# A change to a kernel

A Trainium2 kernel in raw Bass for eight cores. Each change is traced through the code before it is run; then its result is given, and at the end why.

## The inputs

From the reference program:

~~~python
kernel_name = 'mk_cond_seq_d2_seqx_r4_e12c2b'
~~~

The reference program's inputs, by name, type and shape, before any split over the cores:

~~~text
x: float32 [8, 512, 288]
cond_1152: float32 [8, 288]
L0_cond_W_qkv: float32 [288, 864]
L0_cond_b_qkv: float32 [864]
L0_cond_W_proj: float32 [288, 288]
L0_cond_b_proj: float32 [288]
L0_cond_W_fc1: float32 [288, 1152]
L0_cond_b_fc1: float32 [1152]
L0_cond_W_fc2: float32 [1152, 288]
L0_cond_b_fc2: float32 [288]
L0_cond_W_ada: float32 [288, 1728]
L0_cond_b_ada: float32 [1728]
L1_cond_ln1_w: float32 [288]
L1_cond_ln1_b: float32 [288]
L1_cond_wq: float32 [288, 288]
L1_cond_wk: float32 [288, 288]
L1_cond_wv: float32 [288, 288]
L1_cond_wo: float32 [288, 288]
L1_cond_wo_b: float32 [288]
L1_cond_ln2_w: float32 [288]
L1_cond_ln2_b: float32 [288]
L1_cond_fc1_w: float32 [288, 1152]
L1_cond_fc1_b: float32 [1152]
L1_cond_fc2_w: float32 [1152, 288]
L1_cond_fc2_b: float32 [288]
L1_cond_ada_w: float32 [288, 1728]
L1_cond_ada_b: float32 [1728]
~~~

## The kernel

This version passes the check below. Parts that the changes do not touch are left out, as marked.

~~~python
import numpy as np
import concourse.bass as bass
from concourse import mybir
from contextlib import ExitStack
F32 = mybir.dt.float32
F32R = mybir.dt.float32r
ALU = mybir.AluOpType
ACT = mybir.ActivationFunctionType
AX = mybir.AxisListType
CORES, LAYERS = 8, 2
TOK, C, HEADS = 512, 288, 16
HD = C // HEADS
FF = 4 * C
P = 128
TT = TOK // P
# ... lines 16 to 22 stand in the diff
HP = HEADS // 2
SIDE = 64
# ... lines 25 to 29 left out
QK_UNITS = (((0, 0, 6), (0, 6, 6)), ((0, 12, 4), (1, 12, 4)), ((1, 0, 6), (1, 6, 6)))
# ... lines 31 to 33 left out
GROUP = 4
GROUPS = HEADS // GROUP
# ... lines 36 to 38 left out
PER_GROUP = 2 * GROUP
NS = 2 * GROUPS * PER_GROUP
AHEAD = 13
BLOCKS = NS // GROUP
MX_RING = 4
W_RING = 3
SCALE = float(HD) ** -0.5
EPS = (1e-6, 1e-5)
(W_QKV0, W_QKV1, W_QKV_TAIL, W_PROJ, W_PROJ_TAIL, W_FC1_0, W_FC1_1, W_FC1_TAIL,
 W_FC2_0, W_FC2_1, W_FC2_2) = range(11)
CHUNKS = 11
TAILS = (W_QKV_TAIL, W_PROJ_TAIL, W_FC1_TAIL)
GATED = {W_PROJ: 0, W_PROJ_TAIL: 0, W_FC2_0: 1, W_FC2_1: 1, W_FC2_2: 1}
# ... lines 52 to 55 left out
    which, first, _ = QK_UNITS[unit][tile]
    return which, first // 2 + lp
def stack_of(which, p):
# ... lines 59 to 164 stand in the diff
    for t in range(-AHEAD, NS):
        if t >= 0:
# ... lines 167 to 176 left out
    for n in range(BLOCKS):
        at[GROUP * n + 5 if n < BLOCKS - 1 else NS].append(("pv", layer, n))
        if n % 2:
            end = GROUP * n + 6 if n < BLOCKS - 1 else NS
            at[end].append(("o_out", layer, n // 2))
            at[end + 1].append(("ot", layer, n // 2))
            at[end + 2].append(("o_norm", layer, n // 2))
# ... lines 184 to 195 stand in the diff
WIDE_BANKS = (6, 7, 0, 1, 2, 3, 4)
BANK = {}
def bank_units():
    had = [0] * NBANK
    turn = {}
    def add(ring, *unit):
# ... lines 202 to 224 left out
        elif s[0] in ("qk", "sel", "v", "proj", "fc1", "fc2", "ot", "mx", "ada_row", "ada_t", "ada_gate"):
            add(lin, *s)
bank_units()
def two_layers(nc, x_in, cond, mask_in, ident_in, W, out):
    ctx = ExitStack()
    with ctx:
        def sb(name, shape, dt=F32):
            return ctx.enter_context(nc.sbuf_tensor(name, list(shape), dt))
        def sem(name):
            return ctx.enter_context(nc.semaphore(name))
        def sems(name, count):
            return [sem(f"{name}{n}") for n in range(count)]
# ... lines 237 to 244 left out
        qk_lo = sb("qk_lo", (P, QK_RING, 2, HALF), F32R)
        sel = sb("sel", (P, 2, 2, 3, P), F32R)
# ... lines 247 to 259 stand in the diff
        veps = sb("veps", (P, 2, HT))
        rstd = sb("rstd", (P, 2, HT))
# ... lines 262 to 268 stand in the diff
        ada_bufs = [a.rearrange("p (k n) -> p k n", k=3)
                    for a in (probs_flat[:, 0:6 * C], probs_flat[:, 6 * C:12 * C], uf[:, 0:6 * C])]
        def ada_buf(layer, pair):
# ... lines 272 to 278 stand in the diff
        ln_wb = sb("ln_wb", (P, 4, 3))
# ... lines 280 to 282 left out
        bank_done, bank_free = sems("bank_done", NBANK), sems("bank_free", NBANK)
        const_in, lomask_in, cond_in, x_in_sem, ln_in = sem("const_in"), sem("lomask_in"), sem("cond_in"), sems("x_in", 2), sem("ln_in")
        zeroed, v_ones, sel_step, sel_set, qk_ones = sem("zeroed"), sem("v_ones"), sem("sel_step"), sem("sel_set"), sem("qk_ones")
        cond_exp, cond_step, ada_in, b2_in = sem("cond_exp"), sem("cond_step"), sems("ada_in", 3), sem("b2_in")
        ada_step, gate_ready = sem("ada_step"), sem("gate_ready")
# ... lines 288 to 300 stand in the diff
                eng.wait_ge(s, value)
        def bank_to_fill(eng, *unit):
            b, n = BANK[unit]
            wait(eng, bank_free[b], n)
            return ps_bank[b], bank_done[b]
        def bank_filled(eng, *unit):
            b, n = BANK[unit]
            eng.wait_ge(bank_done[b], n + 1)
            return ps_bank[b], bank_free[b]
        def taken_out(eng, *unit):
            b, n = BANK[unit]
            eng.wait_ge(bank_free[b], n + 1)
        def qk_use(layer, h, u):
            units = [s for s in STEPS if s[0] == "qk"]
            return units.index(("qk", layer, h, u))
        def qk_unit_before(n):
            return [s for s in STEPS if s[0] == "qk"][n][1:]
# ... lines 318 to 324 stand in the diff
            return NS // PER_PAIR * layer + m
        def pv_read(eng, layer, n):
            if n % 2 == 0:
                eng.wait_ge(pv_half, BLOCKS // 2 * layer + n // 2 + 1)
# ... lines 329 to 366 left out
        def qkv_over(eng):
            for tt in range(TT):
                taken_out(eng, "v", 0, tt)
# ... lines 370 to 375 stand in the diff
            sp.wait_ge(zeroed, 1)
            sp.dma_start(csil[:, 0, 0:2], cond[0, 0:2 * P].rearrange("(k p) -> p k", p=P), allow_slow_non_contiguous=True).then_inc(cond_in, 16)
            sp.dma_start(csil[0:TAIL, 0, 2:3], cond[0, 2 * P:C].rearrange("(p o) -> p o", o=1)).then_inc(cond_in, 16)
# ... lines 379 to 405 left out
            for step in STEPS:
# ... lines 407 to 432 left out
                elif kind == "x2" and args[0] == LAYERS - 1:
                    tt = args[1]
                    taken_out(sp, "fc2", LAYERS - 1, tt)
                    sp.dma_start(out[0, P * tt:P * (tt + 1), :], x[:, tt, :]).then_inc(stored, 16)
            sp.wait_ge(stored, 16 * TT)
        @block.tensor
        def _(pe):
            mm, tr = nc.tensor.matmul, nc.tensor.transpose
            pairs = [(0, 0), (1, 1), (2, 0), (3, 1), (0, 2), (1, 3)]
            def split_products(ps, left, right):
                for i, (a, w) in enumerate(pairs):
# ... lines 444 to 451 stand in the diff
                def __init__(self, tile, cols):
                    self.tile, self.cols, self.acts = tile, cols, False
                def __call__(self, k):
                    return self.tile[0:P if k < 4 else KT_TAIL, k, self.cols]
            def transposes(src, main, tail):
                ps, done = bank_to_fill(pe, *main)
                for f in range(2):
                    for i in range(HT):
                        last = tr(ps[:, HALF * f + P * i:HALF * f + P * (i + 1)], src[:, i, P * f:P * (f + 1)], ident[:, :])
# ... lines 461 to 467 stand in the diff
                kind, args = step[0], step[1:]
# ... lines 469 to 482 left out
                elif kind == "ada_gate":
# ... lines 484 to 488 left out
                    for k in range(3):
                        rows = P if k < 2 else TAIL + 1
                        last = mm(ps[:, 0:C], csil_bc[0:rows, k, :], buf[0:rows, k, b0:b0 + C], start=(k == 0), stop=(k == 2))
                    last.then_inc(done, 1)
                elif kind == "ada_t":
                    layer, pair = args
                    n = 32 * len(ADA_ROWS[pair])
                    taken_out(pe, "ada_row", layer, pair)
# ... lines 497 to 503 stand in the diff
                    transposes(xn, ("tr_main",) + args, ("tr_tail",) + args)
                elif kind == "qk":
                    layer, h, u = args
                    pe.wait_ge(lo_done[0], 2 * (2 * layer + h + 1))
                    weights_ready(pe, layer, W_QKV_TAIL)
                    ps, done = bank_to_fill(pe, *step)
# ... lines 510 to 516 stand in the diff
                    u, both = STACKS[e]
# ... lines 518 to 520 left out
                    ps, done = bank_to_fill(pe, *step)
                    for b, (tile, lp) in enumerate(both):
# ... lines 523 to 525 left out
                        last = mm(half, sel[:, which, 1, lp, :], qk_lo[:, r, tile, :], start=False, stop=True)
                    last.then_inc(done, 1)
                elif kind == "v":
                    layer, tt = args
# ... lines 530 to 536 stand in the diff
                    h, p, qt, i = s // 32, s // 4 % HP, s // 2 % 2, s % 2
# ... lines 538 to 566 left out
                elif kind == "pv":
# ... lines 568 to 584 left out
                    last.then_inc(bank_done[PV_BANK] if kk else pv_half, 1)
                elif kind == "ot":
                    layer, g = args
                    taken_out(pe, "pv", layer, g)
                    ps, done = bank_to_fill(pe, *step)
                    for i in range(HT):
                        last = tr(ps[:, P * i:P * (i + 1)], o_sb[:, P * i:P * (i + 1)], ident[:, :])
# ... lines 592 to 598 stand in the diff
                    taken_out(pe, "tro_main", layer, tt // HT)
# ... lines 600 to 606 stand in the diff
                    pe.wait_ge(lo_done[1], 2 * (2 * layer + h + 1))
                    weights_ready(pe, layer, W_FC1_TAIL)
# ... lines 609 to 615 stand in the diff
                    H, i = 2 * layer + tt // HT, tt % HT
                    weights_ready(pe, layer, W_FC2_2)
                    ps, done = bank_to_fill(pe, *step)
                    for c in range(3):
                        if c == 1:
                            pe.wait_ge(hid_lo_pool, H + 1)
# ... lines 622 to 629 left out
        def _(act):
            fn = nc.scalar.activation
            gelu = (ACT.Gelu_apprx_tanh, ACT.Gelu)
            for step in STEPS:
                kind, args = step[0], step[1:]
                if kind == "ada_c":
                    act.wait_ge(cond_in, 32)
                    fn(csil[:, 1, :], csil[:, 0, :], ACT.Exp, scale=-1.0).then_inc(cond_exp, 1)
                elif kind == "ada_row":
                    layer, pair = args
                    n = 32 * len(ADA_ROWS[pair])
                    if (layer, pair) != (0, 0):
                        bank_filled(act, "ada_t", *((layer, pair - 1) if pair else (layer - 1, 2)))
# ... lines 643 to 651 stand in the diff
                    fn(gate[:, layer, ch // 3, :], ps[:, 0:C], ACT.Copy).then_inc(free, 1)
                elif kind == "w_split" and layer_start(*args):
                    layer, chunk = args
                    act.wait_ge(*chunk_in(layer, chunk))
                    fn(w_qkv[:, chunk, :], stage(layer, chunk)[:, 0:3 * C], ACT.Copy).then_inc(w_high, 1)
                elif kind == "mod":
                    n, layer, h = args
                    before = ln_before(n, layer, h)
                    if before:
                        act.wait_ge(lo_done[before[0]], 2 * (2 * before[1] + before[2] + 1))
                    if (n, layer, h) == (1, 0, 0):
                        bank_filled(act, "ada_t", 1, 2)
                    if layer == 0:
                        for pair in range(n, 2 * n + 1):
                            taken_out(act, "ada_t", 0, pair)
# ... lines 667 to 676 stand in the diff
                       scale=mod_a[0:r, layer, n, 2:3], bias=mod_b[0:r, layer, n, 2:3]).then_inc(free, 1)
# ... lines 678 to 732 left out
                elif kind == "o_out":
                    layer, g = args
                    G = 2 * GROUPS * layer + g
                    ps, free = bank_filled(act, "pv", layer, g)
                    if G:
                        bank_filled(act, "ot", *divmod(G - 1, 2 * GROUPS))
                    fn(o_sb[:, :], ps[:, 0:HALF], ACT.Copy).then_inc(free, 1)
# ... lines 740 to 768 stand in the diff
            v.memset(csil[:, :, :], 0.0).then_inc(zeroed, 1)
            v.memset(ln_wb[:, :, :], 0.0).then_inc(zeroed, 1)
# ... lines 771 to 810 stand in the diff
                    dve.wait_ge(cond_exp, 1)
                    v.tensor_scalar(csil[:, 2, :], csil[:, 1, :], 1.0, None, ALU.add).then_inc(cond_step, 1)
# ... lines 813 to 815 left out
                    v.tensor_tensor(csil[:, 3, :], csil[:, 0, :], csil[:, 1, :], ALU.mult).then_inc(cond_step, 1)
# ... lines 817 to 842 left out
                elif kind == "w_split" and args[1] in TAILS:
# ... lines 844 to 853 left out
                        qkv_over(dve)
# ... lines 855 to 861 stand in the diff
                        v.memset(dst[3 * TAIL:KT_TAIL, 4, 0:cols].bitcast(F32), 0.0)
                    v.tensor_copy(dst[0:rows, 4, 0:cols], raw).then_inc(w_tail_step, 1)
                    dve.wait_ge(w_tail_step, 4 * layer + (1, 3, 4)[TAILS.index(chunk)])
# ... lines 865 to 891 stand in the diff
                    rows = HD * QK_UNITS[u][0][2]
                    ps, free = bank_filled(dve, "qk", layer, h, u)
                    dve.wait_ge(qkh_done, n + 1)
                    v.tensor_tensor(qk_lo[0:rows, n % QK_RING, :, :].rearrange("p b n -> p (b n)"), ps[0:rows, :],
                                    qk_hi[0:rows, n % QK_RING, :, :].rearrange("p b n -> p (b n)").bitcast(F32),
                                    ALU.subtract).then_inc(free, 1)
# ... lines 898 to 922 left out
                elif kind == "o_norm":
# ... lines 924 to 929 left out
                    v.reciprocal(osum[:, :, :, :], o[:, :, :, HD:HD + 1]).then_inc(osum_done, 1)
                    dve.wait_ge(osum_done, G + 1)
                    if gg == 0 and G:
                        bank_filled(dve, "tro_tail", *divmod(G // GROUPS - 1, 2))
# ... lines 934 to 953 stand in the diff
                    if kind == "x2":
                        dve.wait_ge(gb_done, 2 * layer + tt // HT + 1)
                    ps, free = bank_filled(dve, "proj" if kind == "x1" else "fc2", layer, tt)
# ... lines 957 to 975 stand in the diff
            g.memset(qk_hi[:, :, :, :].bitcast(F32), 1.0)
# ... lines 977 to 987 left out
            for step in STEPS:
# ... lines 989 to 995 left out
                elif kind == "w_split" and args[1] not in TAILS:
# ... lines 997 to 1012 left out
                    elif chunk == W_PROJ:
                        raw = raw[:, 0:2 * C].rearrange("p (f n) -> p f n", n=C)
                        high, low = w_proj[:, 0:2, :], w_proj[:, 2:4, :]
                    else:
                        dst, cols = (w_qkv, 3 * C) if chunk in (W_QKV0, W_QKV1) else (w_fc1, FF)
                        k = chunk in (W_QKV1, W_FC1_1)
# ... lines 1019 to 1025 stand in the diff
                    if not layer_start(layer, chunk):
# ... lines 1027 to 1033 stand in the diff
                elif kind == "split" and args[0] == 1:
                    n, layer, h = args
                    pool.wait_ge(xn_ready[1], 2 * layer + h + 1)
                    pool.wait_ge(gate_ready, layer + 1)
                    half = x[:, HT * h:HT * (h + 1), :]
# ... lines 1039 to 1048 stand in the diff
        'L1_cond_ln2_b', 'L1_cond_fc1_w', 'L1_cond_fc1_b', 'L1_cond_fc2_w', 'L1_cond_fc2_b', 'L1_cond_ada_w',
        'L1_cond_ada_b']
# ... lines 1051 to 1057 left out
    def give(name, a, split=False):
        for core, arrays in enumerate(cores):
            arrays[name] = _np.ascontiguousarray(a[core:core + 1] if split else a)
        shape, kind = cores[0][name].shape, _mybir.dt.from_np(cores[0][name].dtype)
# ... lines 1062 to 1083 left out
~~~

## The check

Each version is built for the chip and then run in the instruction-level simulator with its race detector on. The run must end, and the outputs must be finite and agree with the reference within bounds. A version can fail by a data race, a semaphore race, a deadlock, NaN or inf, wrong values, a read of memory that it has not written, or a refusal by the build. The simulator fills memory that was never written with NaN and refuses most reads of bytes that still belong to an earlier tile.

## Change 1, to the kernel above

~~~diff
--- before.py
+++ after.py
@@ -16,7 +16,6 @@
 HALF = TOK // 2
 HT = HALF // P
 TAIL = C - 2 * P
-CREP = 2 * P + 3 * TAIL
 KT_TAIL = 3 * TAIL + 2
 FT = FF // P
 PAIRS = (FT + 1) // 2
@@ -59,106 +58,91 @@
     return next(e for e, (u, ab) in enumerate(STACKS) if any(pair_heads(u, *x) == (which, p) for x in ab))
 def schedule():
     steps = [("ada_c",), ("ada_load", 0, 0), ("w_load", 0, 0), ("w_load", 0, 1), ("w_load", 0, 2), ("consts",),
-             ("ada_load", 0, 1), ("ada_load", 0, 2), ("b2_load",),
-             ("ln", 0, 0, 0), ("w_split", 0, 0), ("w_split", 0, 1), ("w_split", 0, 2),
-             ("tr", 0, 0, 0), ("ada_row", 0, 0), ("ada_t", 0, 0), ("mod", 0, 0, 0), ("split", 0, 0, 0), ("ln", 0, 0, 1)]
-    steps += qk_steps(0, 0) + v_steps(0, 0) + [("w_load", 0, c) for c in FIRST_LOADS]
-    steps += pre_steps(0, 1)[1:] + qk_steps(0, 1)
-    steps += [("ada_gate", 0, 2), ("ada_row", 0, 1), ("ada_t", 0, 1), ("ada_row", 0, 2), ("ada_t", 0, 2), ("ada_gate", 0, 5),
-              ("b2_gate", 0), ("ada_load", 1, 0)]
-    steps += [("w_split", 0, W_PROJ), ("w_split", 0, W_PROJ_TAIL)]
+             ("ada_load", 0, 1), ("ada_load", 0, 2), ("b2_load",)]
+    steps += ln_steps(0, 0, 0) + [("ln_a", 0, 0, 1), ("tr", 0, 0, 0), ("ln_b", 0, 0, 1), ("ada_row", 0, 0), ("ada_t", 0, 0),
+                                  ("mod", 0, 0, 0), ("w_split", 0, 0), ("w_split", 0, 1), ("w_split", 0, 2), ("split", 0, 0, 0),
+                                  ("tr", 0, 0, 1), ("mod", 0, 0, 1), ("split", 0, 0, 1)]
+    steps += [("qk", 0, 0, 2), ("qk_out", 0, 0, 2), ("qk", 0, 1, 2), ("qk_out", 0, 1, 2), ("qk", 0, 0, 0)] + sel_steps(0, 0, 2) + [("ada_gate", 0, 2)]
+    steps += [("qk_out", 0, 0, 0)] + sel_steps(0, 1, 2) + sel_steps(0, 0, 0)
+    steps += [("w_load", 0, c) for c in FIRST_LOADS]
     for layer in range(LAYERS):
         at = attention_steps(layer)
-        extra = {t: [] for t in range(-AHEAD, NS)}
-        for off, step in first_half_rest(layer):
-            extra[off].append(step)
+        more = fill_steps(layer) + early_half(layer) + (list(MODULATION) if layer == 0 else [])
         if layer == 0:
-            for off, step in ADA_AT:
-                extra[off].append(step)
             for c in range(W_PROJ):
-                extra[36 + 4 * c].append(("w_load", 1, c))
-                extra[42 + 4 * c].append(("w_split", 1, c))
-            for c in FIRST_LOADS:
-                extra[58].append(("w_load", 1, c))
+                more += [(36 + 4 * c, ("w_load", 1, c)), (42 + 4 * c, ("w_split", 1, c))]
+            more += [(58, ("w_load", 1, c)) for c in FIRST_LOADS]
         for c, at_load, at_split in LATER_WEIGHTS[layer]:
             if at_load is not None:
-                extra[at_load].append(("w_load", layer, c))
-            extra[at_split].append(("w_split", layer, c))
-        for off, step in early_half(layer):
-            extra[EARLY_AT + off].append(step)
+                more.append((at_load, ("w_load", layer, c)))
+            more.append((at_split, ("w_split", layer, c)))
+        for t, step in more:
+            at[t].append(step)
         steps.append(("attention", layer))
-        for t in range(-AHEAD, NS):
-            steps += at[t] + extra[t]
-        for t in range(NS, NS + 8):
+        for t in range(-AHEAD, NS + 8):
             steps += at[t]
         steps.append(("attention_end", layer))
-        steps += late_steps(layer)
+        steps += boundary(layer)
     return steps
 def layer_start(layer, chunk):
     return layer == 0 and chunk in (W_QKV0, W_QKV1)
 def split_counts(layer, chunk):
     tails = sum(n in TAILS for n in range(chunk + 1))
     return (CHUNKS - len(TAILS)) * layer + chunk + 1 - tails, len(TAILS) * layer + tails
-def pre_steps(layer, h):
-    return [("ln", 0, layer, h), ("tr", 0, layer, h), ("mod", 0, layer, h), ("split", 0, layer, h)]
+def ln_steps(n, layer, h):
+    return [("ln_a", n, layer, h), ("ln_b", n, layer, h)]
+def feed_steps(n, layer, h):
+    return [("tr", n, layer, h), ("mod", n, layer, h), ("split", n, layer, h)]
 def sel_steps(layer, h, unit):
     return [("sel", layer, h, e) for e, (u, _) in enumerate(STACKS) if u == unit]
-def qk_steps(layer, h):
-    if h == 1:
-        return [("qk", layer, h, 2), ("qk_out", layer, h, 2)] + sel_steps(layer, h, 2)
-    return ([("qk", layer, h, 2), ("qk", layer, h, 1), ("qk_out", layer, h, 2)] + sel_steps(layer, h, 2)
-            + [("qk_out", layer, h, 1), ("qk", layer, h, 0)] + sel_steps(layer, h, 1) + [("qk_out", layer, h, 0)]
-            + sel_steps(layer, h, 0))
-def first_half_rest(layer):
-    at = [(-AHEAD, ("v", layer, HT)), (-AHEAD + 1, ("v_out", layer, HT)), (-AHEAD + 1, ("v", layer, HT + 1)),
-          (-AHEAD + 2, ("v_out", layer, HT + 1))]
-    t = -AHEAD + 3
-    for u in (1, 0):
-        at += [(t, ("qk", layer, 1, u)), (t + 1, ("qk_out", layer, 1, u))]
-        t += 3
-        for step in sel_steps(layer, 1, u):
-            at.append((t, step))
-            t += 2
+def spread(t, gap, steps):
+    return [(t + gap * i, s) for i, s in enumerate(steps)]
+def fill_steps(layer):
+    t = -AHEAD
+    at = []
+    if layer == 0:
+        at += [(t, ("qk", layer, 0, 1)), (t + 1, ("qk_out", layer, 0, 1))]
+        at += spread(t + 3, 1, sel_steps(layer, 0, 1))
+        at += spread(t + 1, 1, [("v", layer, 0), ("v", layer, 1)]) + spread(t + 2, 1, [("v_out", layer, 0), ("v_out", layer, 1)])
+    at += [(t + 5, ("qk", layer, 1, 1)), (t + 6, ("qk_out", layer, 1, 1))] + spread(t + 8, 1, sel_steps(layer, 1, 1))
+    at += spread(t + 10, 1, [("v", layer, HT), ("v", layer, HT + 1)]) + spread(t + 11, 1, [("v_out", layer, HT), ("v_out", layer, HT + 1)])
+    at += [(t + 14, ("qk", layer, 1, 0)), (t + 16, ("qk_out", layer, 1, 0))] + spread(t + 18, 2, sel_steps(layer, 1, 0))
     return at
-def v_steps(layer, h):
-    tiles = [HT * h + i for i in range(HT)]
-    return [("v", layer, tt) for tt in tiles] + [("v_out", layer, tt) for tt in tiles]
 def early_half(layer):
-    at = [(0, ("tro", layer, 0)), (1, ("tro_hi", layer, 0)), (1, ("tro_lo", layer, 0)),
-          (3, ("proj", layer, 0)), (4, ("proj", layer, 1)), (5, ("x1", layer, 0)), (6, ("x1", layer, 1)),
-          (7, ("ln", 1, layer, 0)), (11, ("tr", 1, layer, 0)), (13, ("mod", 1, layer, 0)), (14, ("split", 1, layer, 0))]
-    for u in range(PAIRS):
-        at += [(16 + 2 * u, ("fc1", layer, 0, u)), (17 + 2 * u, ("fc1_out", layer, 0, u))]
-    return at
-def late_steps(layer):
-    late = (HT, HT + 1)
-    steps = [("gelu", layer, 0), ("tro", layer, 1), ("tro_hi", layer, 1), ("tro_lo", layer, 1)]
-    steps += [("hsplit", layer, 0, c) for c in range(3)]
-    steps += [("proj", layer, tt) for tt in late] + [("x1", layer, tt) for tt in late]
-    steps += [("ln", 1, layer, 1), ("fc2", layer, 0), ("x2", layer, 0), ("tr", 1, layer, 1), ("mod", 1, layer, 1),
-              ("split", 1, layer, 1), ("fc2", layer, 1), ("x2", layer, 1)]
+    return [(38, ("tro", layer, 0)), (39, ("tro_hi", layer, 0)), (39, ("tro_lo", layer, 0)),
+            (42, ("proj", layer, 0)), (43, ("x1", layer, 0)), (44, ("proj", layer, 1)), (45, ("x1", layer, 1)),
+            (46, ("ln_a", 1, layer, 0)), (48, ("ln_b", 1, layer, 0)), (51, ("tr", 1, layer, 0)), (52, ("mod", 1, layer, 0)),
+            (54, ("split", 1, layer, 0))]
+def fc1_steps(layer, h, units):
+    steps = []
+    for u in units:
+        steps += [("fc1", layer, h, u), ("fc1_out", layer, h, u)]
+    return steps
+def boundary(layer):
     more = layer < LAYERS - 1
+    steps = fc1_steps(layer, 0, (0,)) + [("tro", layer, 1), ("tro_hi", layer, 1), ("tro_lo", layer, 1)]
+    steps += fc1_steps(layer, 0, (1,)) + [("hsplit", layer, 0, 0)]
+    steps += [("proj", layer, HT), ("x1", layer, HT), ("proj", layer, HT + 1), ("x1", layer, HT + 1), ("ln_a", 1, layer, 1)]
+    steps += fc1_steps(layer, 0, (2,)) + [("hsplit", layer, 0, 1), ("ln_b", 1, layer, 1)]
+    steps += fc1_steps(layer, 0, (3, 4)) + [("hsplit", layer, 0, 2), ("tr", 1, layer, 1), ("mod", 1, layer, 1), ("split", 1, layer, 1)]
+    for tt in range(HT):
+        steps += [("fc2", layer, tt), ("x2", layer, tt)]
     if more:
-        steps.append(("ln", 0, layer + 1, 0))
-    for u in range(PAIRS + 1):
-        if u < PAIRS:
-            steps.append(("fc1", layer, 1, u))
-        if u >= 1:
-            steps.append(("fc1_out", layer, 1, u - 1))
+        steps += [("ln_a", 0, layer + 1, 0)]
+    steps += fc1_steps(layer, 1, (0, 1)) + ([("ln_b", 0, layer + 1, 0)] if more else []) + [("hsplit", layer, 1, 0)]
+    steps += fc1_steps(layer, 1, (2,)) + [("hsplit", layer, 1, 1)] + fc1_steps(layer, 1, (3, 4)) + [("hsplit", layer, 1, 2)]
     if more:
-        steps += pre_steps(layer + 1, 0)[1:3]
-    steps += [("hsplit", layer, 1, c) for c in range(3)]
+        steps += feed_steps(0, layer + 1, 0)
+        steps += [("w_split", layer + 1, W_PROJ), ("w_split", layer + 1, W_PROJ_TAIL), ("w_load", layer + 1, W_FC1_1), ("w_load", layer + 1, W_FC1_TAIL)]
+    for tt in range(HT, TT):
+        steps += [("fc2", layer, tt), ("x2", layer, tt)]
     if more:
-        steps += [pre_steps(layer + 1, 0)[3], ("w_split", layer + 1, W_PROJ), ("w_split", layer + 1, W_PROJ_TAIL),
-                  ("w_load", layer + 1, W_FC1_1), ("w_load", layer + 1, W_FC1_TAIL)]
-    if more:
-        qk = qk_steps(layer + 1, 0)
-        steps += [("fc2", layer, HT), ("x2", layer, HT), ("fc2", layer, HT + 1), ("x2", layer, HT + 1)]
-        steps += qk[:6] + [("ln", 0, layer + 1, 1)] + qk[6:] + v_steps(layer + 1, 0)
-        steps += pre_steps(layer + 1, 1)[1:] + qk_steps(layer + 1, 1)
-        steps.append(("w_split", layer + 1, W_FC1_TAIL))
-    else:
-        steps += [("fc2", layer, tt) for tt in late] + [("x2", layer, tt) for tt in late]
+        n = layer + 1
+        steps += [("ln_a", 0, n, 1), ("qk", n, 0, 2), ("qk_out", n, 0, 2), ("qk", n, 0, 0), ("ln_b", 0, n, 1)] + sel_steps(n, 0, 2)
+        steps += [("tr", 0, n, 1), ("mod", 0, n, 1), ("qk_out", n, 0, 0), ("split", 0, n, 1)] + sel_steps(n, 0, 0) + [("qk", n, 0, 1), ("qk_out", n, 0, 1)]
+        steps += [("qk", n, 1, 2), ("qk_out", n, 1, 2)] + sel_steps(n, 0, 1)
+        steps += [("v", n, 0), ("v_out", n, 0), ("v", n, 1), ("v_out", n, 1)] + sel_steps(n, 1, 2)
+        steps.append(("w_split", n, W_FC1_TAIL))
     return steps
 def attention_steps(layer):
     at = {t: [] for t in range(-AHEAD, NS + 8)}
@@ -184,12 +168,12 @@
     return at
 FIRST_LOADS = (W_PROJ, W_PROJ_TAIL, W_FC1_0)
 LATER_WEIGHTS = (
-    ((W_FC1_0, None, -10), (W_FC1_1, -11, -2), (W_FC1_TAIL, -11, 0), (W_FC2_0, -8, 8), (W_FC2_1, 2, 16), (W_FC2_2, 3, 24)),
+    ((W_PROJ, None, -12), (W_PROJ_TAIL, None, -8), (W_FC1_0, None, -8), (W_FC1_1, -12, -2), (W_FC1_TAIL, -8, 6), (W_FC2_0, -6, 13), (W_FC2_1, 2, 18), (W_FC2_2, 8, 24)),
     ((W_FC1_0, None, -12), (W_FC1_1, None, -8), (W_FC2_0, -10, 2), (W_FC2_1, -6, 10), (W_FC2_2, -6, 16)))
-EARLY_AT = 38
-ADA_AT = ((-8, ("ada_row", 1, 0)), (-7, ("ada_load", 1, 1)), (-6, ("ada_t", 1, 0)), (4, ("ada_gate", 1, 2)),
-          (5, ("ada_row", 1, 1)), (6, ("ada_load", 1, 2)), (7, ("ada_t", 1, 1)), (16, ("ada_row", 1, 2)),
-          (17, ("ada_gate", 1, 5)), (18, ("ada_t", 1, 2)), (19, ("b2_gate", 1)))
+MODULATION = ((4, ("ada_row", 0, 1)), (5, ("ada_t", 0, 1)), (8, ("ada_row", 0, 2)), (9, ("ada_t", 0, 2)),
+              (10, ("ada_gate", 0, 5)), (11, ("b2_gate", 0)), (11, ("ada_load", 1, 0)),
+              (19, ("ada_row", 1, 0)), (20, ("ada_load", 1, 1)), (21, ("ada_t", 1, 0)), (26, ("ada_gate", 1, 2)), (27, ("ada_row", 1, 1)),
+              (28, ("ada_load", 1, 2)), (29, ("ada_t", 1, 1)), (34, ("ada_row", 1, 2)), (35, ("ada_t", 1, 2)), (36, ("ada_gate", 1, 5)), (37, ("b2_gate", 1)))
 STEPS = schedule()
 NBANK = 8
 S1_BANKS, S2_BANKS, PV_BANK, LIN_BANKS = (0, 1, 2), (3, 4), 5, (6, 7)
@@ -247,13 +231,14 @@
         v_sb = sb("v_sb", (P, TT, VPAD))
         probs = sb("probs", (P, 2, GROUP, TOK))
         o_sb = sb("o_sb", (P, HALF))
-        on = sb("on", (P, HT, CREP))
+        on = sb("on", (P, HT, C))
         osum = sb("osum", (P, HT, GROUP, 1))
         hid = sb("hid", (P, 2, FT, HALF), F32R)
         uf = sb("uf", (P, FT * HALF))
-        hact = [sb("hpre", (P, 5, HALF), F32R), sb("hpost", (P, 5, HALF), F32R)]
+        hpre, hpost = sb("hpre", (P, 5, HALF), F32R), sb("hpost", (P, 5, HALF), F32R)
+        hact = [[hpre, hid[:, 0, 0:5, :]], [hpost, hpost]]
         hf = sb("hf", (P, 3, HALF))
-        xn = sb("xn", (P, HT, CREP))
+        xn = sb("xn", (P, HT, C))
         x = sb("residual", (P, TT, C))
         stats = sb("stats", (P, 2, HT, 6))
         mv = sb("mv", (P, 2, HT, 2))
@@ -262,7 +247,7 @@
         neghalf = sb("neghalf", (P, HT))
         mx = sb("mx", (P, MX_RING, 2, 2))
         mx_part = sb("mx_part", (P, MX_RING, 2, 2, 2), F32R)
-        mx_rows = hid[0:4, 0, 0:MX_RING, :]
+        mx_rows = hid[0:4, 1, 0:MX_RING, :]
         ident = sb("ident", (P, P))
         lomask = sb("lomask", (P, 1))
         probs_flat = probs[:, :, :, :].rearrange("p a h n -> p (a h n)")
@@ -272,7 +257,7 @@
             return ada_bufs[2 if layer else pair]
         csil = sb("csil", (P, 4, 3))
         csil_bc = sb("csil_bc", (P, 3, P))
-        ada_rows = hf[0:2 * 32, :, :].rearrange("p k n -> p (k n)")[:, 0:CREP]
+        ada_rows = hf[0:2 * 32, :, :].rearrange("p k n -> p (k n)")[:, 0:C]
         mod_a = sb("mod_a", (P, LAYERS, 2, 3))
         mod_b = sb("mod_b", (P, LAYERS, 2, 3))
         mod_t = sb("mod_t", (P, 3))
@@ -288,13 +273,13 @@
         w_in, w_gated, w_high, w_low = sems("w_in", W_RING), sem("w_gated"), sem("w_high"), sem("w_low")
         w_tail_step, w_tail = sem("w_tail_step"), sem("w_tail")
         ln_step, rstd_done, xn_ready = sems("ln_step", 2), sems("rstd_done", 2), sems("xn_ready", 2)
-        mod_done, hi_done, lo_done = sems("mod_done", 2), sems("hi_done", 2), sems("lo_done", 2)
+        mod_first, hi_done, lo_done = sems("mod_first", 2), sems("hi_done", 2), sems("lo_done", 2)
         qkh_done = sem("qkh_done")
         mx_hi, mx_lo, mx_in = sem("mx_hi"), sem("mx_lo"), sems("mx_in", MX_RING)
         pv_half = sem("pv_half")
-        osum_done, on_ready, tro_hi = sem("osum_done"), sem("on_ready"), sem("tro_hi")
-        gb_done, gelu_done = sem("gb_done"), sem("gelu_done")
-        hid_hi, hid_lo_dve, hid_lo_pool = sem("hid_hi"), sem("hid_lo_dve"), sem("hid_lo_pool")
+        osum_done, tro_hi = sem("osum_done"), sem("tro_hi")
+        gb_done = sem("gb_done")
+        hid_lo_dve, hid_lo_pool = sem("hid_lo_dve"), sem("hid_lo_pool")
         stored = sem("stored")
         def wait(eng, s, value):
             if value > 0:
@@ -318,7 +303,7 @@
         def last_stack(layer, h, u):
             return ("sel", layer, h, max(e for e, (v, _) in enumerate(STACKS) if v == u))
         def ln_before(n, layer, h):
-            norms = [s[1:] for s in STEPS if s[0] == "ln"]
+            norms = [s[1:] for s in STEPS if s[0] == "ln_b"]
             at = norms.index((n, layer, h))
             return norms[at - 1] if at else None
         def pair_no(layer, m):
@@ -370,6 +355,11 @@
             for h in range(2):
                 for u in range(len(QK_UNITS)):
                     taken_out(eng, "qk", 0, h, u)
+        def hidden_low(eng, e, layer, h, c):
+            for u in range(3 * c // 2, (3 * c + 2) // 2 + 1):
+                taken_out(eng, "fc1", layer, h, u)
+            part = uf[:, 3 * HALF * c:3 * HALF * (c + 1)].rearrange("p (f n) -> p f n", n=HALF)
+            return e.tensor_tensor(hid[:, 1, 3 * c:3 * c + 3, :], part, hid[:, 0, 3 * c:3 * c + 3, :].bitcast(F32), ALU.subtract)
         block = ctx.enter_context(nc.Block())
         @block.sync
         def _(sp):
@@ -444,8 +434,8 @@
                     mm(ps, left(a if left.acts else w), right(w if left.acts else a), start=(i == 0), stop=False)
                 return mm(ps, left(4), right(4), start=False, stop=True)
             class Acts:
-                def __init__(self, kind, tok):
-                    self.tile, self.tok, self.acts = hact[kind], tok, True
+                def __init__(self, tile, tok):
+                    self.tile, self.tok, self.acts = tile, tok, True
                 def __call__(self, k):
                     return self.tile[0:P if k < 4 else KT_TAIL, k, self.tok]
             class Weights:
@@ -461,7 +451,8 @@
                 last.then_inc(done, 1)
                 ps, done = bank_to_fill(pe, *tail)
                 for i in range(HT):
-                    last = tr(ps[0:3 * TAIL, P * i:P * (i + 1)], src[:, i, 2 * P:CREP], ident[:, :])
+                    for r in range(3):
+                        last = mm(ps[TAIL * r:TAIL * (r + 1), P * i:P * (i + 1)], src[:, i, 2 * P:C], ident[:, :], start=True, stop=True)
                 last.then_inc(done, 1)
             pe.wait_ge(const_in, 16)
             for step in STEPS:
@@ -497,7 +488,9 @@
                     ps, done = bank_to_fill(pe, *step)
                     for f in range(2):
                         tr(ps[:, 64 * f:64 * f + n], ada_rows[0:n, P * f:P * (f + 1)], ident[0:n, 0:n])
-                    tr(ps[0:3 * TAIL, 128:128 + n], ada_rows[0:n, 2 * P:CREP], ident[0:n, 0:n]).then_inc(done, 1)
+                    for r in range(3):
+                        last = mm(ps[TAIL * r:TAIL * (r + 1), 128:128 + n], ada_rows[0:n, 2 * P:C], ident[0:n, 0:n], start=True, stop=True)
+                    last.then_inc(done, 1)
                 elif kind == "tr":
                     n, layer, h = args
                     pe.wait_ge(xn_ready[n], 2 * layer + h + 1)
@@ -510,7 +503,7 @@
                     for b, (which, first, heads) in enumerate(QK_UNITS[u]):
                         c0, rows = C * which + HD * first, HD * heads
                         last = split_products(ps[0:rows, HALF * b:HALF * (b + 1)], Weights(w_qkv, slice(c0, c0 + rows)),
-                                              Acts(0, slice(0, HALF)))
+                                              Acts(hact[0][h], slice(0, HALF)))
                     last.then_inc(done, 1)
                 elif kind == "sel":
                     layer, h, e = args
@@ -530,7 +523,7 @@
                     ps, done = bank_to_fill(pe, *step)
                     pe.wait_ge(lo_done[0], 2 * (2 * layer + tt // HT + 1))
                     weights_ready(pe, layer, W_QKV_TAIL)
-                    split_products(ps[:, 0:C], Acts(0, slice(P * (tt % HT), P * (tt % HT + 1))),
+                    split_products(ps[:, 0:C], Acts(hact[0][tt // HT], slice(P * (tt % HT), P * (tt % HT + 1))),
                                    Weights(w_qkv, slice(2 * C, 3 * C))).then_inc(done, 1)
                 elif kind == "s1":
                     layer, s = args
@@ -592,7 +585,7 @@
                     last.then_inc(done, 1)
                 elif kind == "tro":
                     layer, h = args
-                    pe.wait_ge(on_ready, 2 * layer + h + 1)
+                    taken_out(pe, "ot", layer, GROUPS * (h + 1) - 1)
                     transposes(on, ("tro_main",) + args, ("tro_tail",) + args)
                 elif kind == "proj":
                     layer, tt = args
@@ -600,7 +593,7 @@
                     taken_out(pe, "tro_tail", layer, tt // HT)
                     weights_ready(pe, layer, W_PROJ_TAIL)
                     ps, done = bank_to_fill(pe, *step)
-                    split_products(ps[:, 0:C], Acts(1, slice(P * (tt % HT), P * (tt % HT + 1))),
+                    split_products(ps[:, 0:C], Acts(hpre, slice(P * (tt % HT), P * (tt % HT + 1))),
                                    Weights(w_proj, slice(0, C))).then_inc(done, 1)
                 elif kind == "fc1":
                     layer, h, u = args
@@ -609,7 +602,7 @@
                     ps, done = bank_to_fill(pe, *step)
                     for f in range(2 * u, min(2 * u + 2, FT)):
                         last = split_products(ps[:, HALF * (f % 2):HALF * (f % 2 + 1)], Weights(w_fc1, slice(P * f, P * (f + 1))),
-                                              Acts(1, slice(0, HALF)))
+                                              Acts(hpost, slice(0, HALF)))
                     last.then_inc(done, 1)
                 elif kind == "fc2":
                     layer, tt = args
@@ -643,9 +636,7 @@
                     if (layer, pair) == (0, 1):
                         act.wait_ge(lo_done[0], 4)
                     ps, free = bank_filled(act, *step)
-                    fn(ada_rows[0:n, 0:2 * P], ps[0:n, 0:2 * P], ACT.Copy)
-                    fn(ada_rows[0:n, 2 * P:CREP].rearrange("p (r n) -> p r n", n=TAIL),
-                       ps[0:n, None, 2 * P:C].to_broadcast([n, 3, TAIL]), ACT.Copy).then_inc(free, 1)
+                    fn(ada_rows[0:n, :], ps[0:n, 0:C], ACT.Copy).then_inc(free, 1)
                 elif kind == "ada_gate":
                     layer, ch = args
                     ps, free = bank_filled(act, *step)
@@ -667,10 +658,9 @@
                     else:
                         act.wait_ge(ada_step, 3 * (n + 1))
                     ps, free = bank_filled(act, "tr_main", n, layer, h)
-                    for f in range(2):
-                        last = fn(hf[:, f, :], ps[:, HALF * f:HALF * (f + 1)], ACT.Identity,
-                                  scale=mod_a[:, layer, n, f:f + 1], bias=mod_b[:, layer, n, f:f + 1])
-                    last.then_inc(free, 1)
+                    for f, made in enumerate((mod_first[n], free)):
+                        fn(hf[:, f, :], ps[:, HALF * f:HALF * (f + 1)], ACT.Identity,
+                           scale=mod_a[:, layer, n, f:f + 1], bias=mod_b[:, layer, n, f:f + 1]).then_inc(made, 1)
                     ps, free = bank_filled(act, "tr_tail", n, layer, h)
                     r = 3 * TAIL
                     fn(hf[0:r, 2, :], ps[0:r, 0:HALF], ACT.Identity,
@@ -740,29 +730,26 @@
                 elif kind == "tro_hi":
                     layer, h = args
                     ps, _ = bank_filled(act, "tro_main", layer, h)
-                    fn(hact[1][:, 0:2, :].rearrange("p f n -> p (f n)"), ps[:, :], ACT.Copy).then_inc(tro_hi, 1)
+                    fn(hpre[:, 0:2, :].rearrange("p f n -> p (f n)"), ps[:, :], ACT.Copy).then_inc(tro_hi, 1)
                     ps, _ = bank_filled(act, "tro_tail", layer, h)
-                    fn(hact[1][0:3 * TAIL, 4, :], ps[0:3 * TAIL, 0:HALF], ACT.Copy).then_inc(tro_hi, 1)
+                    fn(hpre[0:3 * TAIL, 4, :], ps[0:3 * TAIL, 0:HALF], ACT.Copy).then_inc(tro_hi, 1)
                 elif kind == "fc1_out":
                     layer, h, u = args
                     H = 2 * layer + h
                     if u == 0:
+                        bank_filled(act, "s2", layer, NS - 1)
                         if H:
                             act.wait_ge(hid_lo_dve, 2 * H)
                             act.wait_ge(hid_lo_pool, H)
+                            bank_filled(act, "fc2", *((layer, HT - 1) if h else (layer - 1, TT - 1)))
                         else:
                             taken_out(act, "ada_row", 1, 2)
                             taken_out(act, "ada_gate", 1, 5)
                     ps, free = bank_filled(act, "fc1", layer, h, u)
-                    size = HALF * (min(2 * u + 2, FT) - 2 * u)
-                    fn(uf[:, TOK * u:TOK * u + size], ps[:, 0:size], gelu[layer] if h else ACT.Copy).then_inc(free, 1)
-                elif kind == "gelu" and args[1] == 0:
-                    layer, h = args
-                    for u in range(PAIRS):
-                        taken_out(act, "fc1", layer, h, u)
-                    for c in range(3):
-                        part = uf[:, 3 * HALF * c:3 * HALF * (c + 1)]
-                        fn(part, part, gelu[layer]).then_inc(gelu_done, 1)
+                    f0, f1 = 2 * u, min(2 * u + 2, FT)
+                    size = HALF * (f1 - f0)
+                    fn(uf[:, TOK * u:TOK * u + size], ps[:, 0:size], gelu[layer])
+                    fn(hid[:, 0, f0:f1, :].rearrange("p f n -> p (f n)"), ps[:, 0:size], gelu[layer]).then_inc(free, 1)
         @block.vector
         def _(dve):
             v = nc.vector
@@ -771,40 +758,10 @@
             v.memset(neghalf[:, :], -0.5)
             v.memset(mod_a[:, :, :, :], 0.0)
             v.memset(mod_b[:, :, :, :], 0.0)
-            v.memset(hact[0][96:P, 4, :].bitcast(F32), 1.0)
-            v.memset(hact[1][96:P, 4, :].bitcast(F32), 1.0)
+            v.memset(hpre[96:P, 4, :].bitcast(F32), 1.0)
+            v.memset(hpost[96:P, 4, :].bitcast(F32), 1.0)
             v.memset(v_sb[:, :, :], 0.0).then_inc(v_ones, 1)
             dve.wait_ge(v_ones, 1)
-            def norm(n, layer, h):
-                H = 2 * layer + h
-                st, avg, src = stats[:, n, :, :], mv[:, n, :, :], x[:, HT * h:HT * (h + 1), :]
-                if n == 1:
-                    for tt in range(HT * h, HT * (h + 1)):
-                        taken_out(dve, "proj", layer, tt)
-                elif layer == 0:
-                    dve.wait_ge(x_in_sem[h], 16)
-                else:
-                    for tt in range(HT * h, HT * (h + 1)):
-                        taken_out(dve, "fc2", layer - 1, tt)
-                for i in range(HT):
-                    last = v.bn_stats(st[:, i, :], src[:, i, :])
-                last.then_inc(ln_step[n], 1)
-                dve.wait_ge(ln_step[n], 3 * H + 1)
-                for i in range(HT):
-                    last = v.bn_aggr(avg[:, i, :], st[:, i, :])
-                last.then_inc(ln_step[n], 1)
-                dve.wait_ge(ln_step[n], 3 * H + 2)
-                v.tensor_scalar(veps[:, n, :], avg[:, :, 1], EPS[layer], None, ALU.add).then_inc(ln_step[n], 1)
-                dve.wait_ge(rstd_done[n], H + 1)
-                before = ln_before(n, layer, h)
-                if before:
-                    bank_filled(dve, "tr_tail", *before)
-                for i in range(HT):
-                    v.tensor_scalar(xn[:, i, 0:2 * P], src[:, i, 0:2 * P], avg[:, i, 0:1], rstd[:, n, i:i + 1], ALU.subtract, ALU.mult)
-                    last = v.tensor_scalar(xn[:, i, 2 * P:CREP].rearrange("p (r n) -> p r n", n=TAIL),
-                                           src[:, i, None, 2 * P:C].to_broadcast([P, 3, TAIL]),
-                                           avg[:, i, 0:1], rstd[:, n, i:i + 1], ALU.subtract, ALU.mult)
-                last.then_inc(xn_ready[n], 1)
             for step in STEPS:
                 kind, args = step[0], step[1:]
                 if kind == "ada_c":
@@ -855,7 +812,7 @@
                     if layer and chunk == W_FC1_TAIL:
                         taken_out(dve, "fc1", 0, 1, PAIRS - 1)
                     if chunk in GATED:
-                        dve.wait_ge(gate_ready, layer + 1)
+                        taken_out(dve, "ada_gate", layer, 2)
                         v.tensor_tensor(raw, raw, gate[0:rows, layer, 0, :], ALU.mult).then_inc(w_tail_step, 1)
                         dve.wait_ge(w_tail_step, 4 * layer + 2)
                     if rows < KT_TAIL:
@@ -865,27 +822,56 @@
                     stacked = dst[0:rows, 4, 0:cols]
                     v.scalar_tensor_tensor(out=stacked, in0=stacked.bitcast(F32), scalar=lomask[0:rows, 0:1], in1=raw,
                                            op0=ALU.mult, op1=ALU.add).then_inc(w_tail, 1)
-                elif kind == "ln":
-                    norm(*args)
+                elif kind == "ln_a":
+                    n, layer, h = args
+                    H = 2 * layer + h
+                    st, avg = stats[:, n, :, :], mv[:, n, :, :]
+                    for i in range(HT):
+                        tt = HT * h + i
+                        if n == 1:
+                            taken_out(dve, "proj", layer, tt)
+                        elif layer:
+                            taken_out(dve, "fc2", layer - 1, tt)
+                        elif i == 0:
+                            dve.wait_ge(x_in_sem[h], 16)
+                        last = v.bn_stats(st[:, i, :], x[:, tt, :])
+                    last.then_inc(ln_step[n], 1)
+                    dve.wait_ge(ln_step[n], 3 * H + 1)
+                    for i in range(HT):
+                        last = v.bn_aggr(avg[:, i, :], st[:, i, :])
+                    last.then_inc(ln_step[n], 1)
+                    dve.wait_ge(ln_step[n], 3 * H + 2)
+                    v.tensor_scalar(veps[:, n, :], avg[:, :, 1], EPS[layer], None, ALU.add).then_inc(ln_step[n], 1)
+                elif kind == "ln_b":
+                    n, layer, h = args
+                    dve.wait_ge(rstd_done[n], 2 * layer + h + 1)
+                    before = ln_before(n, layer, h)
+                    if before:
+                        bank_filled(dve, "tr_tail", *before)
+                    for i in range(HT):
+                        last = v.tensor_scalar(xn[:, i, :], x[:, HT * h + i, :], mv[:, n, i, 0:1], rstd[:, n, i:i + 1], ALU.subtract, ALU.mult)
+                    last.then_inc(xn_ready[n], 1)
                 elif kind == "split":
                     n, layer, h = args
                     H = 2 * layer + h
+                    tile, r = hact[n][h], 3 * TAIL
+                    if n == 1 and H:
+                        bank_filled(dve, "fc1", *divmod(H - 1, 2), PAIRS - 1)
+                    elif n == 0 and layer:
+                        bank_filled(dve, "fc2" if h else "proj", layer - 1, TT - 1)
+                    if n == 0 and h == 1:
+                        v.memset(tile[96:P, 4, :].bitcast(F32), 1.0)
+                    dve.wait_ge(mod_first[n], H + 1)
+                    v.tensor_copy(tile[:, 0, :], hf[:, 0, :]).then_inc(hi_done[n], 1)
                     taken_out(dve, "tr_main", *args)
+                    v.tensor_copy(tile[:, 1, :], hf[:, 1, :]).then_inc(hi_done[n], 1)
                     taken_out(dve, "tr_tail", *args)
-                    if n == 0 and H:
-                        before = divmod(H - 1, 2)
-                        for tt in range(HT * before[1], HT * (before[1] + 1)):
-                            bank_filled(dve, "v", before[0], tt)
-                        for u in range(len(QK_UNITS)):
-                            bank_filled(dve, "qk", *before, u)
-                    tile, whole, r = hact[n], hf, 3 * TAIL
-                    v.tensor_copy(tile[:, 0:2, :], whole[:, 0:2, :]).then_inc(hi_done[n], 1)
-                    v.tensor_copy(tile[0:r, 4, :], whole[0:r, 2, :]).then_inc(hi_done[n], 1)
-                    dve.wait_ge(hi_done[n], 2 * H + 1)
-                    v.tensor_tensor(tile[:, 2:4, :], whole[:, 0:2, :], tile[:, 0:2, :].bitcast(F32), ALU.subtract).then_inc(lo_done[n], 1)
-                    dve.wait_ge(hi_done[n], 2 * H + 2)
+                    v.tensor_copy(tile[0:r, 4, :], hf[0:r, 2, :]).then_inc(hi_done[n], 1)
+                    dve.wait_ge(hi_done[n], 3 * H + 2)
+                    v.tensor_tensor(tile[:, 2:4, :], hf[:, 0:2, :], tile[:, 0:2, :].bitcast(F32), ALU.subtract).then_inc(lo_done[n], 1)
+                    dve.wait_ge(hi_done[n], 3 * H + 3)
                     mid = tile[TAIL:2 * TAIL, 4, :]
-                    v.tensor_tensor(mid, whole[TAIL:2 * TAIL, 2, :], mid.bitcast(F32), ALU.subtract).then_inc(lo_done[n], 1)
+                    v.tensor_tensor(mid, hf[TAIL:2 * TAIL, 2, :], mid.bitcast(F32), ALU.subtract).then_inc(lo_done[n], 1)
                 elif kind == "qk_out":
                     layer, h, u = args
                     n = qk_use(layer, h, u)
@@ -934,20 +920,16 @@
                     width = GROUP * HD
                     v.tensor_tensor(on[:, :, width * gg:width * (gg + 1)].rearrange("p t (h d) -> p t h d", d=HD),
                                     o[:, :, :, 0:HD], osum[:, :, :, :].to_broadcast([P, HT, GROUP, HD]), ALU.mult).then_inc(free, 1)
-                    if gg == GROUPS - 1:
-                        taken_out(dve, "ot", layer, g)
-                        v.tensor_copy(on[:, :, C:CREP].rearrange("p t (a n) -> p t a n", n=TAIL),
-                                      on[:, :, None, 2 * P:C].to_broadcast([P, HT, 2, TAIL])).then_inc(on_ready, 1)
                 elif kind == "tro_lo":
                     layer, h = args
                     H = 2 * layer + h
                     ps, free = bank_filled(dve, "tro_main", layer, h)
                     dve.wait_ge(tro_hi, 2 * H + 1)
-                    v.tensor_tensor(hact[1][:, 2:4, :].rearrange("p f n -> p (f n)"), ps[:, :],
-                                    hact[1][:, 0:2, :].rearrange("p f n -> p (f n)").bitcast(F32), ALU.subtract).then_inc(free, 1)
+                    v.tensor_tensor(hpre[:, 2:4, :].rearrange("p f n -> p (f n)"), ps[:, :],
+                                    hpre[:, 0:2, :].rearrange("p f n -> p (f n)").bitcast(F32), ALU.subtract).then_inc(free, 1)
                     ps, free = bank_filled(dve, "tro_tail", layer, h)
                     dve.wait_ge(tro_hi, 2 * H + 2)
-                    mid = hact[1][TAIL:2 * TAIL, 4, :]
+                    mid = hpre[TAIL:2 * TAIL, 4, :]
                     v.tensor_tensor(mid, ps[TAIL:2 * TAIL, 0:HALF], mid.bitcast(F32), ALU.subtract).then_inc(free, 1)
                 elif kind in ("x1", "x2"):
                     layer, tt = args
@@ -957,19 +939,8 @@
                     v.tensor_tensor(x[:, tt, :], x[:, tt, :], ps[:, 0:C], ALU.add).then_inc(free, 1)
                 elif kind == "hsplit":
                     layer, h, c = args
-                    H = 2 * layer + h
-                    if h == 0:
-                        dve.wait_ge(gelu_done, 3 * layer + c + 1)
-                        bank_filled(dve, "s2", layer, NS - 1)
-                    else:
-                        for u in range(3 * c // 2, (3 * c + 2) // 2 + 1):
-                            taken_out(dve, "fc1", layer, h, u)
-                    part = uf[:, 3 * HALF * c:3 * HALF * (c + 1)].rearrange("p (f n) -> p f n", n=HALF)
-                    high, low = (hid[:, a, 3 * c:3 * c + 3, :] for a in range(2))
-                    v.tensor_copy(high, part).then_inc(hid_hi, 1)
                     if c != 1:
-                        dve.wait_ge(hid_hi, 3 * H + c + 1)
-                        v.tensor_tensor(low, part, high.bitcast(F32), ALU.subtract).then_inc(hid_lo_dve, 1)
+                        hidden_low(dve, v, layer, h, c).then_inc(hid_lo_dve, 1)
         @block.gpsimd
         def _(pool):
             g = nc.gpsimd
@@ -1019,7 +990,7 @@
                         raw = raw[:, 0:cols]
                         high, low = dst[:, int(k), :], dst[:, 2 + k, :]
                     if chunk in GATED:
-                        pool.wait_ge(gate_ready, layer + 1)
+                        taken_out(pool, "ada_gate", layer, (2, 5)[GATED[chunk]])
                         gates = gate[:, layer, GATED[chunk]:GATED[chunk] + 1, :].to_broadcast(list(raw.shape))
                         g.tensor_tensor(raw, raw, gates, ALU.mult).then_inc(w_gated, 1)
                         pool.wait_ge(w_gated, 4 * layer + (W_PROJ, W_FC2_0, W_FC2_1, W_FC2_2).index(chunk) + 1)
@@ -1027,7 +998,7 @@
                         g.tensor_copy(high, raw).then_inc(w_high, 1)
                     pool.wait_ge(w_high, main)
                     g.tensor_tensor(low, raw, high.bitcast(F32), ALU.subtract).then_inc(w_low, 1)
-                elif kind == "ln":
+                elif kind == "ln_a":
                     n, layer, h = args
                     pool.wait_ge(ln_step[n], 3 * (2 * layer + h + 1))
                     g.tensor_tensor(rstd[:, n, :], veps[:, n, :], neghalf[:, :], ALU.pow).then_inc(rstd_done[n], 1)
@@ -1039,10 +1010,7 @@
                     g.tensor_tensor(half, half, gate_b2[:, layer:layer + 1, :].to_broadcast([P, HT, C]), ALU.add).then_inc(gb_done, 1)
                 elif kind == "hsplit" and args[2] == 1:
                     layer, h, c = args
-                    pool.wait_ge(hid_hi, 3 * (2 * layer + h) + c + 1)
-                    part = uf[:, 3 * HALF * c:3 * HALF * (c + 1)].rearrange("p (f n) -> p f n", n=HALF)
-                    high, low = (hid[:, a, 3 * c:3 * c + 3, :] for a in range(2))
-                    g.tensor_tensor(low, part, high.bitcast(F32), ALU.subtract).then_inc(hid_lo_pool, 1)
+                    hidden_low(pool, g, layer, h, c).then_inc(hid_lo_pool, 1)
 _INS = ['x', 'cond_1152', 'L0_cond_W_qkv', 'L0_cond_b_qkv', 'L0_cond_W_proj', 'L0_cond_b_proj', 'L0_cond_W_fc1',
         'L0_cond_b_fc1', 'L0_cond_W_fc2', 'L0_cond_b_fc2', 'L0_cond_W_ada', 'L0_cond_b_ada', 'L1_cond_ln1_w',
         'L1_cond_ln1_b', 'L1_cond_wq', 'L1_cond_wk', 'L1_cond_wv', 'L1_cond_wo', 'L1_cond_wo_b', 'L1_cond_ln2_w',
~~~

### Trace

1. Hunks in diff order.
- Constants: `CREP` goes, so `xn`, `on` and `ada_rows` shrink to width C = 288.
- Schedule: `ln` is split into `ln_a`/`ln_b`. The fill steps are spread through attention. `boundary` replaces `late_steps`. `MODULATION` replaces `ADA_AT`, and `ada_row`/`ada_t` 0,1 and 0,2 move into attention.
- `LATER_WEIGHTS`: new offsets.
- Buffers: `hact[0][1]` is now `hid[:, 0, 0:5, :]`, and `mx_rows` moves to `hid[0:4, 1, ...]`.
- Semaphores: `mod_first` replaces `mod_done`; `on_ready`, `gelu_done` and `hid_hi` go.
- PE: tails are made by three matmuls into partitions 0, 32 and 64; `tro` waits on `ot`.
- ACT: `ada_row` is one copy, `mod` signals `mod_first`, and `fc1_out` writes `uf` and `hid`.
- DVE/Pool: the gate wait becomes `taken_out(..."ada_gate"...)`; `split` takes three copies; `hidden_low` is shared.

2. Tail matmuls. `src[:, i, 2 * P:C]` is [128, 32] stationary against `ident` [128, 128], giving [32, 128] at `ps[TAIL * r:...]`, with starts 0, 32, 64. Do the `start=True` flags harm one another? The Trainium skill's PSUM page states that such a flag clears bits, not data, for the bank in the written quadrants. Nothing accumulates here, so i = 1 leaves the data of i = 0 intact. In `ada_t`, the columns 128:128+n get the same treatment after two transposes at columns 0 and 64. All sums are single products, so this closes.

3. `hid` as the QKV activations of half 1. For layer 0 the DVE memset covers partitions 96..127 of plane 4, and copies fill planes 0, 1 and rows 0:96 of plane 4. The subtractions fill planes 2 and 3. `KT_TAIL` = 98, so every row read is written, and PE waits `lo_done[0]`. For layer 1 `split` waits `bank_filled(dve, "fc2"..., TT - 1)`, the last reader of `hid` in layer 0, and `fc2` itself waits the low-part semaphores. The later overwrite in `fc1_out` waits `bank_filled(act, "s2", layer, NS - 1)`, issued on PE after the `qk` and `v` of half 1. MATMULs complete in program order, so this closes too.

4. `hpre` is shared by QKV half 0 and proj. `tro_hi` waits `tro_main`, which PE issues after `qk`/`v` of half 0 and after the proj tiles of the earlier half. `split` (0, 1, 0) waits `bank_filled` on `proj` (0, 3). `hpost`: `split` (1, 0, 1) has H = 1, divmod(0, 2) = (0, 0), and waits `fc1` 0, 0, 4, which `boundary` places earlier. No gap appears.

5. `mod_first[n]` rises once per half, and `split` waits H + 1. `hi_done` rises three per half; the waits 3H + 2 and 3H + 3 match planes 1 and tail. `ln_before` over `ln_b` gives (0,0,0), (0,0,1), (1,0,0), (1,0,1), (0,1,0), (0,1,1) and so on, the order of the `mod` steps. `hf` is protected by `lo_done`. `ada_row` 0,1 waits `lo_done[0]` >= 4, which both splits reach before attention.

6. Gates. `gate` slot ch // 3 is written by ACT with the bank's free increment, and `taken_out` waits for exactly that. `ada_gate` 0,2 precedes the split of W_PROJ at -12. `ada_gate` 0,5 at 10 precedes W_FC2_0 at 13. Consistent.

7. Modulation weights. `ada_bufs` puts layer 0's pair 0 at `probs_flat[:, 0:6 * C]`, pair 1 at `probs_flat[:, 6 * C:12 * C]`, pair 2 in `uf`, and `ada_buf` returns `ada_bufs[2 if layer else pair]`. With C = 288, pair 1 is columns 1728..3455 of `probs`, three k planes of 576. Before the change `ada_row` 0,1 stood before `("attention", 0)`; now it is `(4, ("ada_row", 0, 1))`. Does attention write `probs` before that read?

8. `probs` is (P, 2, GROUP, TOK) = 2 x 4 x 512 columns. `pv` of block n sits at `GROUP * n + 5`, so the probabilities of scores 0..3 must be produced by step 5. Taking score s in slot s // 4 % 2, place s % 4, which the shape and the block size suggest:
- s = 0 fills 0..511.
- s = 3 fills 1536..2047.
- s = 4 fills 2048..2559.

Pair 1's first plane is 1728..2303. Its second half, 2016..2303, is chunk 3, the non-gate chunk (`ada_gate` 0,2 takes the other). So s = 3 touches 2016..2047 and s = 4 touches 2048..2303, both columns that `ada_row` 0,1 reads. The ACT lines that write `probs` are left out.

9. Is there an order between the two? On PE, `s2` for scores 0..4 is issued at steps 0..4, and `more` is appended after `at[t]`, so `ada_row` 0,1 comes after `s2` 4. `S2_BANKS` are two, so `s2` 4 needs the bank of score 2 to be freed. That orders the exponentials up to 2 before the read, not score 3 or 4. In the other direction the exponential of score 3 needs only `s2` 3, which PE finishes before `ada_row`. The old order relied on `ada_row` preceding every `s2` on PE; the new schedule loses it. No added line waits `taken_out(..., "ada_row", 0, 1)` before a `probs` write. A hidden one could not serve either: ACT copies `ada_row` 0,1 out itself, after those exponentials, and would wait on itself.

10. Pair 2 by contrast lives in `uf`. `ada_row` 0,2 at 8 and `ada_gate` 0,5 at 10 come before `ada_load` 1,0 at 11, and `fc1_out` for H = 0 waits both layer 1 releases. Pair 1 alone is exposed. `ada_gate` 0,2 stays ahead of attention, hence ahead of every `s2`.

11. Forecast. The buffer moves, tail matmuls, counts and gates all hold. The moved `ada_row` 0,1 reads weights out of `probs` while ACT's softmax writes the same bytes, with no semaphore between PE's read and the write of score 3. Garbage modulation values would also follow, but the detector should meet the unordered accesses first, so a data race is expected. The remaining doubt is the hidden slot mapping of `probs`.

Verdict before the run: it fails with a data race (chance of passing: 8 in 100).

### Result

The version failed with a data race.

~~~text
RaceCondition: Single-core race (core 0)
WRITE(probs) without proper synchronization with prior op READ(probs) which is PE instruction #233, but this WRITE is only synchronized with PE instructions through #228.
Prior Instruction I-664 :  PE Matmult wait:S[bank_free6]>=10 out=[dt.float32@ps6_set:[[512, 32], [1, 288]]] in=[dt.float32@probs_set+2016:[[4096, 128], [1, 288]], dt.float32@csil_bc_set:[[384, 128], [1, 32]]] start_tensor_calc=True stop_tensor_calc=False tile_size=(128, 32) tile_position=(0, 0) 
Current Instruction I-3160 : ACT Activation wait:S[bank_done4]>=4 out=[dt.float32@probs_set+1536:[[4096, 128], [1, 512]]] in=[dt.float32@ps4_set:[[512, 128], [1, 512]], 0, 0.23570226039551584, 0] func=ActivationFunctionType.Exp  update:S[bank_free4]++1
~~~

## Trying a fix

Steps 7 to 9 found this: PE #233, I-664, is `ada_row` 0,1 reading `probs` from column 2016; I-3160 is score 3's `Exp` writing 1536..2047, ordered only through PE #228. The read must precede every `s2`, so it and its `ada_t` return before `attention`.

~~~diff
--- before.py
+++ after.py
@@ -65,4 +65,5 @@
     steps += [("qk", 0, 0, 2), ("qk_out", 0, 0, 2), ("qk", 0, 1, 2), ("qk_out", 0, 1, 2), ("qk", 0, 0, 0)] + sel_steps(0, 0, 2) + [("ada_gate", 0, 2)]
     steps += [("qk_out", 0, 0, 0)] + sel_steps(0, 1, 2) + sel_steps(0, 0, 0)
+    steps += [("ada_row", 0, 1), ("ada_t", 0, 1)]
     steps += [("w_load", 0, c) for c in FIRST_LOADS]
     for layer in range(LAYERS):
@@ -171,5 +172,5 @@
     ((W_PROJ, None, -12), (W_PROJ_TAIL, None, -8), (W_FC1_0, None, -8), (W_FC1_1, -12, -2), (W_FC1_TAIL, -8, 6), (W_FC2_0, -6, 13), (W_FC2_1, 2, 18), (W_FC2_2, 8, 24)),
     ((W_FC1_0, None, -12), (W_FC1_1, None, -8), (W_FC2_0, -10, 2), (W_FC2_1, -6, 10), (W_FC2_2, -6, 16)))
-MODULATION = ((4, ("ada_row", 0, 1)), (5, ("ada_t", 0, 1)), (8, ("ada_row", 0, 2)), (9, ("ada_t", 0, 2)),
+MODULATION = ((8, ("ada_row", 0, 2)), (9, ("ada_t", 0, 2)),
               (10, ("ada_gate", 0, 5)), (11, ("b2_gate", 0)), (11, ("ada_load", 1, 0)),
               (19, ("ada_row", 1, 0)), (20, ("ada_load", 1, 1)), (21, ("ada_t", 1, 0)), (26, ("ada_gate", 1, 2)), (27, ("ada_row", 1, 1)),
~~~

Every `Exp` waits for an `s2` that PE now issues after the read of pair 1, so the bank count orders them. Both splits of half 0 and half 1 stand earlier, so `lo_done[0]` >= 4 is reachable, and the order of the `ada_t` counts is kept. Two units move between bank rings while no printed unit is open. The chief risk is a second fault that the early stop hid. Chance of passing: 77 in 100.

The patched version passed the check.

The pass confirms that returning the two steps cures the fault; it does not show that both moves were needed, and the patched version was not run on a chip. "The read must precede every `s2`" is too strong: the message puts score 3 at 1536, so the read need only precede `s2` 3. The patch gives up spreading these two steps through attention, where a lower offset is another place. The bank ring forecast rests on left-out lines.

## Why change 1 failed

A write must be ordered after an earlier read of the same bytes. The rule comes from the message. Before the change, PE issued the read ahead of every score matmul, and the Trainium skill's TensorE page states that MATMULs complete in program order, so the wait of an `Exp` on its score covered the read. A chip could be harmed: engines are unsynchronized, and ACT could overwrite weights that PE has yet to read (not run).

The trace in hindsight. Steps 7 to 9 decided it. The message confirms the slot that step 8 guessed for score 3, which settles that doubt.

Step 7's "three k planes of 576" holds: 6 * 288 / 3 = 576. Step 9's "A hidden one could not serve either" was argued from the ACT copy-out, not from a printed `probs` write, whose lines are left out.

Step 4 holds as well: the added lines of `split` give both waits that it names, on `proj` (0, 3) and on `fc1` 0, 0, 4. The patched version passed, so no second fault showed in it.

To carry over. When a step that reads a borrowed buffer is moved later in the schedule, work out its columns and check that the next owner's writes there wait for that read, or for something that completes after it.
